# A change to a kernel

A Trainium2 kernel in raw Bass. Each change is traced through the code before it is run; then its result is given, and at the end why.

## The inputs

From the reference program:

~~~python
kernel_name = 'mk_cond_resid_d2_seqx_r2_8d4c5d'
~~~

The reference program's inputs, by name, type and shape:

~~~text
x: float32 [8, 1024, 512]
itok_BxS_0_999: int32 [8, 1024]
itok_BxS_0_4: int32 [8, 1024]
cond_512: float32 [8, 256]
cond_64: float32 [8, 64]
fside_Bx32_0: float32 [8, 32]
mask_BxS_ik0: int32 [8, 1024]
L0_cond_pw_g: float32 [500, 512]
L0_cond_pw_b: float32 [500, 512]
L0_cond_cp_g: float32 [5, 512]
L0_cond_cp_b: float32 [5, 512]
L0_cond_tm_g: float32 [5, 512]
L0_cond_tm_b: float32 [5, 512]
L0_cond_ms_g: float32 [3, 512]
L0_cond_ms_b: float32 [3, 512]
L0_cond_mem_W1: float32 [256, 512]
L0_cond_mem_b1: float32 [512]
L0_cond_mem_W2: float32 [512, 512]
L0_cond_mem_b2: float32 [512]
L0_cond_mem_g: float32 [512]
L0_cond_mem_be: float32 [512]
L0_cond_noi_W1: float32 [64, 512]
L0_cond_noi_b1: float32 [512]
L0_cond_noi_W2: float32 [512, 512]
L0_cond_noi_b2: float32 [512]
L0_cond_noi_g: float32 [512]
L0_cond_noi_be: float32 [512]
L0_cond_res_W1: float32 [32, 512]
L0_cond_res_b1: float32 [512]
L0_cond_res_W2: float32 [512, 512]
L0_cond_res_b2: float32 [512]
L0_cond_res_g: float32 [512]
L0_cond_res_be: float32 [512]
L0_cond_int_W1: float32 [3072, 512]
L0_cond_int_b1: float32 [512]
L0_cond_int_W2: float32 [512, 512]
L0_cond_int_b2: float32 [512]
L0_cond_int_g: float32 [512]
L0_cond_int_be: float32 [512]
L0_cond_aw: float32 [6]
L1_cond_weight: float32 [512, 512]
L1_cond_bias: float32 [512]
L1_cond_affine_w: float32 [512, 256]
L1_cond_affine_b: float32 [512]
~~~

## The kernel

This version passes the check below. Parts that the changes do not touch are left out, as marked.

~~~python
from contextlib import ExitStack
import concourse.bass as bass
from concourse import mybir
F32 = mybir.dt.float32
F32R = mybir.dt.float32r
BF16 = mybir.dt.bfloat16
I32 = mybir.dt.int32
ALU = mybir.AluOpType
ACT = mybir.ActivationFunctionType
AX = mybir.AxisListType
P = 128
D = 512
C = D // P
BATCH, SEQ = 8, 1024
TILES = BATCH * SEQ // P
PER_BATCH = SEQ // P
KINDS, SCALES = 5, 3
ROWS = BATCH + KINDS + SCALES
PARTS = 3
QUAD = 32
TROWS = PARTS * QUAD
EPS = 1e-5
DEMOD_EPS = 1e-8
CLAMP = 256.0
GAIN = 1.0 / 16.0
UNROLL = 2
FIRST = 4
LAST = TILES - 4
def build(nc, x, x_turned, sel, idx_pw, idx_kj, pw_table, kj_table, mlp_x, mlp_w1, mlp_w2, mlp_rows, beta_rows,
          int_w1, int_w2, norm_rows, aw, weight_t, affine_t, affine_b, eye, sel_cmp, out):
    with ExitStack() as ctx:
        def sb(name, shape, dt=F32):
            return ctx.enter_context(nc.sbuf_tensor(name, shape, dt))
        def sem(name):
            return ctx.enter_context(nc.semaphore(name))
        batch_rows_dram = nc.dram_tensor("batch_rows_dram", (BATCH, 2 * D), F32, kind="Internal").ap()
        wname = ("x", "t", "s", "h", "w2", "l1")
        with ExitStack() as before:
            early_hi = {n: before.enter_context(nc.sbuf_tensor(f"early_hi_{n}", [P, C, D], F32))[:] for n in wname}
            raw_w = {n: before.enter_context(nc.sbuf_tensor(f"raw_{n}", [P, C, D], F32))[:] for n in wname}
        w_hi = {n: sb(f"w_hi_{n}", [P, C, D], F32R) for n in wname}
        w_lo = {n: sb(f"w_lo_{n}", [P, C, D], F32R) for n in wname}
        norm_g = sb("norm_g", [P, 4, D])
        ident = sb("ident", [P, P])
        row_table = sb("row_table", [TROWS, D], BF16)
        cmp = sb("cmp", [TROWS, 1])
# ... lines 47 to 49 left out
        half = sb("half", [P, 1])
        batch_rows = sb("batch_rows", [P, 2, 2 * D])
        work = sb("work", [P, 22 * D])
        place = [0]
        def carve(rows):
            a = place[0]
            place[0] += rows * D
            return work[:, a:a + rows * D].rearrange("p (n d) -> p n d", n=rows)
        gb, gk, z = [None, None], [None, None], [None, None]
        gb[0] = carve(2)
# ... lines 60 to 62 left out
        gb[1], xb = carve(2), carve(2)
        hid, vs = carve(1), carve(1)
        place[0] += 2 * D
        x1, yo = carve(2), carve(2)
        assert place[0] == 22 * D
        xt = sb("xt", [P, 2, D])
# ... lines 69 to 76 left out
        ve = {n: sb(f"ve_{n}", [P, 2, 1]) for n in "xau"}
        rs = {n: sb(f"rs_{n}", [P, 2, 1]) for n in "xau"}
        stage = [work[:, (6 + 4 * k) * D:(10 + 4 * k) * D].rearrange("p (c d) -> p c d", c=4) for k in range(4)]
        mlp_w1_in, mlp_w2_in = stage[0], [early_hi[n] for n in ("l1", "w2", "x")]
# ... lines 81 to 83 left out
        affb = stage[0][0:QUAD, 2, :]
        mrows = stage[1][0:TROWS]
        mx = sb("mx", [P, 4, QUAD])
        mh = sb("mh", [TROWS, D])
        mhT = sb("mhT", [P, C, TROWS])
        rowT = sb("rowT", [P, 6, C, ROWS])
        beta = sb("beta", [QUAD, 4, D])
# ... lines 91 to 95 left out
        wsm = soft[:, 3, 0:6]
        pre = ctx.enter_context(nc.psum_tensor("pre", [P, 2, D], F32))
        tb = ctx.enter_context(nc.psum_tensor("tb", [P, 4, D], F32))
        pu = ctx.enter_context(nc.psum_tensor("pu", [P, D], F32))
        py = ctx.enter_context(nc.psum_tensor("py", [P, D], F32))
        table_sum = py[0:ROWS, :]
        ld = {n: sem(f"ld_{n}") for n in (
            "aw", "mx", "mw1", "mrows", "beta", "aff", "affb", "m0", "m1", "m2", "ident", "norm",
            "cmp", "ids", "l1", "w_m", "w_n", "w_r", "w_h", "w_t", "w_s", "w_w2")}
        aw_max, aw_exp, aw_ready = sem("aw_max"), sem("aw_exp"), sem("aw_ready")
        mlp1_mm, mlp1_add, mlp_h, h_tr, hT_ready = (sem(n) for n in ("mlp1_mm", "mlp1_add", "mlp_h", "h_tr", "hT_ready"))
        mlp2_mm = sem("mlp2_mm")
        c_var, c_rs, c_ready, c_tr, rowT_c = (sem(n) for n in ("c_var", "c_rs", "c_ready", "c_tr", "rowT_c"))
        styles_mm, styles_ready, styles_sq, sq_tr, sqT_ready = (
            sem(n) for n in ("styles_mm", "styles_ready", "styles_sq", "sq_tr", "sqT_ready"))
        wt_sq, dco_mm, dco_in, dco_root, dco_ready = (sem(n) for n in ("wt_sq", "dco_mm", "dco_in", "dco_root", "dco_ready"))
        style_stored, dcoef_stored = sem("style_stored"), sem("dcoef_stored")
        beta_tr, rowT_b = sem("beta_tr"), sem("rowT_b")
# ... lines 114 to 120 left out
        x_loaded = [sem(f"x_loaded_{u}") for u in range(2)]
# ... lines 122 to 126 left out
        style_loaded, dcoef_loaded = sem("style_loaded"), sem("dcoef_loaded")
# ... lines 128 to 132 left out
        z_ready, zg_ready, a_ready, zh_ready = sem("z_ready"), sem("zg_ready"), sem("a_ready"), sem("zh_ready")
# ... lines 134 to 139 left out
        hid_ready, u_ready, v_ready, x1_ready, x1s_ready = sem("hid_ready"), sem("u_ready"), sem("v_ready"), sem("x1_ready"), sem("x1s_ready")
        ys_ready, yb_ready, yc_ready, out_ready = sem("ys_ready"), sem("yb_ready"), sem("yc_ready"), sem("out_ready")
        def at_least(eng, s, n):
            if not isinstance(n, int) or n > 0:
                eng.wait_ge(s, n)
        def loaded(eng, sems, t, u):
            eng.wait_ge(sems[u], (t - u) * 8 + 16)
        def apart(eng):
            eng.wait_ge(ld["ident"], 16)
        def value(eng, n):
            return n if isinstance(n, int) else eng.to_reg(n)
        def batch_of(t):
            return t // PER_BATCH
        def batch_slot(t, what):
            b = batch_of(t) % 2
            if isinstance(t, int):
                return batch_rows[:, b, what * D:(what + 1) * D]
            return batch_rows[:].rearrange("p b d -> p (b d)")[:, bass.ds(b * (2 * D) + what * D, D)]
        def iterate(eng, body, between=None):
            for i in range(FIRST):
                body(i, i % 2)
                if i == 0 and between:
                    between()
            with eng.Fori(FIRST, LAST, UNROLL) as i:
                for k in range(UNROLL):
                    body(i + k, k)
            for i in range(LAST, TILES + 2):
                body(i, i % 2)
        def has(t):
            return not isinstance(t, int) or 0 <= t < TILES
        def w1_part(k):
            return int_w1[k * D:(k + 1) * D, :].rearrange("(c p) d -> p c d", p=P)
        block = ctx.enter_context(nc.Block())
        @block.sync
        def _(sp):
            def put(name, place, source):
                sp.dma_start(place, source).then_inc(ld[name], 16)
            def square(w):
                return w.rearrange("(c p) d -> p c d", p=P)
            put("aw", soft[:, 0, 0:6], aw.rearrange("(a k) -> a k", a=1).to_broadcast([P, 6]))
            put("ids", pw_ids[:], idx_pw)
            put("ids", kj_ids[:], idx_kj)
            put("mx", mx[:], mlp_x)
            put("mw1", mlp_w1_in, mlp_w1)
            put("mrows", mrows, mlp_rows)
            put("ident", ident[:], eye)
            put("beta", beta[:], beta_rows)
            put("cmp", cmp[:], sel_cmp)
            sp.dma_start(xt[:, 0, :], x[0:P, :]).then_inc(x_loaded[0], 16)
            sp.dma_start(sel_in[:, 0, :], sel[:, 0:P]).then_inc(sel_loaded[0], 16)
            put("m0", mlp_w2_in[0], square(mlp_w2[0]))
            put("m1", mlp_w2_in[1], square(mlp_w2[1]))
            put("m2", mlp_w2_in[2], square(mlp_w2[2]))
            sp.dma_start(xturn[:, 0, :, :], x_turned[:, 0:P].rearrange("(c p) t -> p c t", p=P)).then_inc(xturn_loaded[0], 16)
            put("w_h", raw_w["h"], w1_part(0))
            sp.wait_ge(mlp1_mm, 1)
            put("aff", aff_raw, affine_t.rearrange("(c p) d -> p c d", p=P))
            put("affb", affb, affine_b)
            put("w_t", raw_w["t"], w1_part(1))
            put("w_m", raw_w["x"], w1_part(2))
# ... lines 200 to 202 left out
            def load(t, u):
                apart(sp)
                at_least(sp, z_ready, t - 1)
                at_least(sp, xb_ready, t - 1)
                sp.dma_start(xt[:, u, :], x[bass.ds(t * P, P), :]).then_inc(x_loaded[u], 16)
                apart(sp)
                at_least(sp, onehot_ready, t - 1)
                sp.dma_start(sel_in[:, u, :], sel[:, bass.ds(t * P, P)]).then_inc(sel_loaded[u], 16)
                apart(sp)
                at_least(sp, lo_ready["x"], t - 1)
                sp.dma_start(xturn[:, u, :, :], x_turned[:, bass.ds(t * P, P)].rearrange("(c p) t -> p c t", p=P)).then_inc(xturn_loaded[u], 16)
            def load_row(b, what, used, arrived):
                apart(sp)
                at_least(sp, used, (b - 1) * PER_BATCH)
                if isinstance(b, int):
                    place = batch_rows[:, b % 2, what * D:(what + 1) * D]
                else:
                    place = batch_rows[:].rearrange("p b d -> p (b d)")[:, bass.ds((b % 2) * (2 * D) + what * D, D)]
                row = batch_rows_dram[bass.ds(b, 1), what * D:(what + 1) * D]
                sp.dma_start(place, row.to_broadcast([P, D])).then_inc(arrived, 16)
            def load_rows(b):
                load_row(b, 0, x1s_ready, style_loaded)
                load_row(b, 1, ys_ready, dcoef_loaded)
            def store(t, u):
                apart(sp)
                sp.wait_ge(out_ready, t + 1)
                sp.dma_start(out[bass.ds(t * P, P), :], yo[:, u, :]).then_inc(out_stored[u], 16)
            load(1, 1)
            put("norm", norm_g[:], norm_rows.rearrange("(a k) d -> a k d", a=1).to_broadcast([P, 4, D]))
# ... lines 232 to 237 left out
            def step(i, u):
                if has(i + 2):
                    load(i + 2, u)
                if has(i - 2):
                    store(i - 2, u)
# ... lines 243 to 257 left out
            for u in range(2):
                sp.wait_ge(out_stored[u], 8 * TILES)
        @block.gpsimd
        def _(pool):
            nc.gpsimd.memset(half[:], -0.5).then_inc(half_set, 1)
            pool.wait_ge(half_set, 1)
            pool.wait_ge(kj_ready, 1)
            pool.wait_ge(ld["ids"], 32)
            def gather(t, u):
                at_least(pool, h_ready, t - 1)
                at_least(pool, turned["h"], t - 1)
                count = value(pool, 2 * t + 2)
                nc.gpsimd.tensor_copy(ids_now[:, u:u + 1], pw_ids[:, bass.ds(t, 1)]).then_inc(ids_copied, 1)
                nc.gpsimd.tensor_copy(ids_now[:, 2 + u:3 + u], kj_index[:, bass.ds(t, 1)]).then_inc(ids_copied, 1)
                apart(pool)
                pool.wait_ge(ids_copied, count)
                pool.indirect_dma_start(gb[u].rearrange("p n d -> p (n d)"), None, pw_table,
                                        bass.IndirectOffsetOnAxis(ids_now[:, u:u + 1], 0)).then_inc(gb_loaded[u], 16)
                pool.indirect_dma_start(gk[u].rearrange("p n d -> p (n d)"), None, kj_table,
                                        bass.IndirectOffsetOnAxis(ids_now[:, 2 + u:3 + u], 0)).then_inc(gk_loaded[u], 16)
            def rstd(n, t, u):
                pool.wait_ge(var_ready[n], t + 1)
                nc.gpsimd.tensor_tensor(rs[n][:, u, :], ve[n][:, u, :], half[:], ALU.pow).then_inc(rstd_ready[n], 1)
            def ahead(f, v):
                rstd("x", f, v)
                pool.wait_ge(z_ready, f + 1)
                loaded(pool, gb_loaded, f, v)
                nc.gpsimd.tensor_tensor(gb[v][:, 0, :], z[v][:, 0, :], gb[v][:, 0, :], ALU.mult).then_inc(zg_ready, 1)
                pool.wait_ge(zg_ready, f + 1)
                nc.gpsimd.tensor_tensor(gb[v][:, 0, :], gb[v][:, 0, :], gb[v][:, 1, :], ALU.add).then_inc(a_ready, 1)
                rstd("a", f, v)
            def add_be(f, v):
                loaded(pool, x_loaded, f, v)
                at_least(pool, x1_ready, f - 1)
                nc.gpsimd.tensor_tensor(xb[:, v, :], xt[:, v, :], norm_g[:, 1, :], ALU.add).then_inc(xb_ready, 1)
            gather(0, 0)
            ahead(0, 0)
            pool.wait_ge(c_var, 1)
            nc.gpsimd.tensor_tensor(rs["u"][0:TROWS, 0, :], ve["u"][0:TROWS, 0, :], half[0:TROWS, :], ALU.pow).then_inc(c_rs, 1)
            pool.wait_ge(c_ready, 1)
            pool.wait_ge(styles_ready, 1)
            gather(1, 1)
            pool.wait_ge(ld["norm"], 16)
            add_be(0, 0)
            def low_w2():
                pool.wait_ge(hi_done["w2"], 1)
                nc.gpsimd.tensor_tensor(w_lo["w2"][:], raw_w["w2"], w_hi["w2"][:].bitcast(F32), ALU.subtract).then_inc(lo_done["w2"], 1)
            def body(i, u):
                f, v = i + 1, 1 - u
                if has(f):
                    ahead(f, v)
                if has(i + 2):
                    gather(i + 2, u)
                if has(i - 1):
                    rstd("u", i - 1, v)
                if has(i - 2):
                    t = i - 2
                    pool.wait_ge(ys_ready, t + 1)
                    nc.gpsimd.tensor_tensor(yo[:, u, :], yo[:, u, :], norm_g[:, 2, :], ALU.add).then_inc(yb_ready, 1)
                    apart(pool)
                    pool.wait_ge(yb_ready, t + 1)
                    nc.gpsimd.tensor_scalar(yo[:, u, :], yo[:, u, :], CLAMP, -CLAMP, ALU.min, ALU.max).then_inc(yc_ready, 1)
                    pool.wait_ge(yc_ready, t + 1)
                    nc.gpsimd.tensor_tensor(yo[:, u, :], yo[:, u, :], x1[:, u, :], ALU.add).then_inc(out_ready, 1)
                if has(i - 1):
                    t = i - 1
                    pool.wait_ge(x1_ready, t + 1)
                    pool.wait_ge(style_loaded, batch_of(t) * 16 + 16)
                    nc.gpsimd.tensor_tensor(vs[:, 0, :], x1[:, v, :], batch_slot(t, 0), ALU.mult).then_inc(x1s_ready, 1)
                if has(f):
                    add_be(f, v)
            iterate(pool, body, low_w2)
        @block.scalar
        def _(act):
            act.wait_ge(aw_max, 1)
            nc.scalar.activation(soft[:, 1, 0:6], soft[:, 0, 0:6], ACT.Exp, bias=soft[:, 2, 0:1]).then_inc(aw_exp, 1)
            act.wait_ge(mlp1_add, 1)
            nc.scalar.activation(mh[:], mh[:], ACT.Silu).then_inc(mlp_h, 1)
            def high(n, scale=None):
                nc.scalar.activation(w_hi[n][:], raw_w[n], ACT.Copy, scale=1.0 if scale is None else scale).then_inc(hi_done[n], 1)
            def split(n, bank, t):
                act.wait_ge(turned[n], t + 1)
                at_least(act, mm_done[n], t)
                nc.scalar.activation(lhs_hi[n][:].rearrange("p c t -> p (c t)"), tb[:, bank, :], ACT.Copy).then_inc(hi_ready[n], 1)
            def split_x(t, u):
                loaded(act, xturn_loaded, t, u)
                at_least(act, mm_done["x"], t)
                nc.scalar.activation(lhs_hi["x"][:], xturn[:, u, :, :], ACT.Copy).then_inc(hi_ready["x"], 1)
            split_x(0, 0)
            act.wait_ge(aw_ready, 1)
            act.wait_ge(ld["w_h"], 16)
            high("h", wsm[:, 0:1])
            act.wait_ge(ld["w_t"], 16)
            high("t", wsm[:, 1:2])
            split("t", 1, 0)
            act.wait_ge(ld["w_m"], 16)
            act.wait_ge(mlp2_mm, 3)
            nc.scalar.activation(wx_part, raw_w["x"], ACT.Copy, scale=wsm[:, 2:3]).then_inc(wm_scaled, 1)
            act.wait_ge(ld["w_s"], 16)
            high("s", wsm[:, 5:6])
            act.wait_ge(wx_sum, 1)
            high("x")
            act.wait_ge(ld["l1"], 16)
            high("l1")
            act.wait_ge(ld["w_w2"], 16)
            high("w2")
            act.wait_ge(table_mm["r"], 1)
            nc.scalar.activation(wt_squares, raw_w["l1"], ACT.Square).then_inc(wt_sq, 1)
            def root():
                act.wait_ge(dco_in, 1)
                nc.scalar.activation(newton, dcoef, ACT.Sqrt).then_inc(dco_root, 1)
            def body(i, u):
                if has(i - 1):
                    split("w2", 0, i - 1)
                if has(i):
                    split("s", 1, i)
                if has(i - 2):
                    split("l1", 2, i - 2)
                if has(i):
                    split("h", 3, i)
                if has(i + 1):
                    split_x(i + 1, 1 - u)
                    split("t", 1, i + 1)
                if has(i):
                    act.wait_ge(mm_done["h"], i + 1)
                    at_least(act, turned["w2"], i)
                    nc.scalar.activation(hid[:, 0, :], pre[:, u, :], ACT.Silu).then_inc(hid_ready, 1)
            iterate(act, body, root)
        @block.vector
        def _(dve):
            steps = [0]
            def link(ins):
                steps[0] += 1
                ins.then_inc(dve_step, 1)
                dve.wait_ge(dve_step, steps[0])
            dve.wait_ge(ld["aw"], 16)
            link(nc.vector.tensor_reduce(soft[:, 2, 1:2], soft[:, 0, 0:6], AX.X, ALU.max))
            nc.vector.tensor_scalar(soft[:, 2, 0:1], soft[:, 2, 1:2], -1.0, None, ALU.mult).then_inc(aw_max, 1)
            dve.wait_ge(aw_exp, 1)
            link(nc.vector.tensor_reduce(soft[:, 2, 2:3], soft[:, 1, 0:6], AX.X, ALU.add))
            link(nc.vector.reciprocal(soft[:, 2, 3:4], soft[:, 2, 2:3]))
            nc.vector.tensor_scalar(wsm, soft[:, 1, 0:6], soft[:, 2, 3:4], None, ALU.mult).then_inc(aw_ready, 1)
            dve.wait_ge(ld["ids"], 32)
            nc.vector.scalar_tensor_tensor(out=kj_index[:], in0=kj_ids[:, 0, :], scalar=float(SCALES), in1=kj_ids[:, 1, :],
                                           op0=ALU.mult, op1=ALU.add).then_inc(kj_ready, 1)
            nc.vector.memset(row_table[:], 0.0)
            link(nc.vector.memset(rowT[:], 0.0))
            dve.wait_ge(mlp1_mm, 1)
            dve.wait_ge(ld["mrows"], 16)
            nc.vector.tensor_tensor(mh[:], tb[0:TROWS, 3, :], mrows[:, 0, :], ALU.add).then_inc(mlp1_add, 1)
            dve.wait_ge(beta_tr, 1)
            dve.wait_ge(aw_ready, 1)
            for k, unit in enumerate((0, 1, 5)):
                src = tb[:, 2, k * C * ROWS:(k + 1) * C * ROWS].rearrange("p (c r) -> p c r", c=C)
                nc.vector.tensor_scalar(rowT[:, unit, :, :], src, wsm[:, unit:unit + 1], None, ALU.mult).then_inc(rowT_b, 1)
            dve.wait_ge(h_tr, 1)
            nc.vector.tensor_copy(mhT[:].rearrange("p c r -> p (c r)"), tb[:, 0, 0:C * TROWS]).then_inc(hT_ready, 1)
            def moments(n, src, t, u):
                count = value(dve, t + 1)
                nc.vector.bn_stats(raw[n][:, u, :], src).then_inc(stats[n], 1)
                apart(dve)
                dve.wait_ge(stats[n], count)
                nc.vector.bn_aggr(mv[n][:, u, :], raw[n][:, u, :]).then_inc(meanvar[n], 1)
                dve.wait_ge(meanvar[n], t + 1)
                nc.vector.tensor_scalar(ve[n][:, u, :], mv[n][:, u, 1:2], EPS, None, ALU.add).then_inc(var_ready[n], 1)
            def low_part(n, bank, t):
                dve.wait_ge(hi_ready[n], t + 1)
                nc.vector.tensor_tensor(lhs_lo[n][:].rearrange("p c t -> p (c t)"), tb[:, bank, :],
                                        lhs_hi[n][:].rearrange("p c t -> p (c t)").bitcast(F32), ALU.subtract).then_inc(lo_ready[n], 1)
            def low_x(t, u):
                dve.wait_ge(hi_ready["x"], t + 1)
                nc.vector.tensor_tensor(lhs_lo["x"][:], xturn[:, u, :, :], lhs_hi["x"][:].bitcast(F32), ALU.subtract).then_inc(lo_ready["x"], 1)
            def normal(f, v):
                dve.wait_ge(rstd_ready["x"], f + 1)
                at_least(dve, zg_ready, f - 1)
                at_least(dve, s_ready, f - 1)
                nc.vector.tensor_scalar(z[v][:, 0, :], xt[:, v, :], mv["x"][:, v, 0:1], rs["x"][:, v, :],
                                        ALU.subtract, ALU.mult).then_inc(z_ready, 1)
            def gated(f, v):
                dve.wait_ge(z_ready, f + 1)
                loaded(dve, gk_loaded, f, v)
                nc.vector.tensor_tensor(gk[v][:, 1, :], z[v][:, 0, :], gk[v][:, 1, :], ALU.mult).then_inc(t_ready, 1)
                nc.vector.tensor_tensor(gk[v][:, 2, :], z[v][:, 0, :], gk[v][:, 2, :], ALU.mult).then_inc(s_ready, 1)
                loaded(dve, sel_loaded, f, v)
                at_least(dve, mm_done["h"], f - 1)
                nc.vector.tensor_scalar(onehot[:, v, :], sel_in[:, v, :], cmp[:, 0:1], None, ALU.is_equal).then_inc(onehot_ready, 1)
            def second_normal(f, v):
                dve.wait_ge(rstd_ready["a"], f + 1)
                nc.vector.tensor_scalar(gb[v][:, 0, :], gb[v][:, 0, :], mv["a"][:, v, 0:1], rs["a"][:, v, :],
                                        ALU.subtract, ALU.mult).then_inc(zh_ready, 1)
                dve.wait_ge(zh_ready, f + 1)
                nc.vector.tensor_tensor(gk[v][:, 0, :], gb[v][:, 0, :], gk[v][:, 0, :], ALU.mult).then_inc(h_ready, 1)
            loaded(dve, x_loaded, 0, 0)
            moments("x", xt[:, 0, :], 0, 0)
            normal(0, 0)
            dve.wait_ge(ld["cmp"], 16)
            gated(0, 0)
            low_x(0, 0)
            dve.wait_ge(a_ready, 1)
            moments("a", gb[0][:, 0, :], 0, 0)
            second_normal(0, 0)
            dve.wait_ge(mlp2_mm, 3)
            link(nc.vector.tensor_tensor(mh[:], tb[0:TROWS, 3, :], mrows[:, 1, :], ALU.add))
            link(nc.vector.bn_stats(raw["u"][0:TROWS, 0, :], mh[:]))
            link(nc.vector.bn_aggr(mv["u"][0:TROWS, 0, :], raw["u"][0:TROWS, 0, :]))
            nc.vector.tensor_scalar(ve["u"][0:TROWS, 0, :], mv["u"][0:TROWS, 0, 1:2], EPS, None, ALU.add).then_inc(c_var, 1)
            dve.wait_ge(c_rs, 1)
            link(nc.vector.tensor_scalar(mh[:], mh[:], mv["u"][0:TROWS, 0, 0:1], rs["u"][0:TROWS, 0, :], ALU.subtract, ALU.mult))
            link(nc.vector.tensor_tensor(mh[:], mh[:], mrows[:, 2, :], ALU.mult))
            nc.vector.tensor_tensor(mh[:], mh[:], mrows[:, 3, :], ALU.add).then_inc(c_ready, 1)
            flat = "p c d -> p (c d)"
            def low(n, scale):
                dve.wait_ge(hi_done[n], 1)
                nc.vector.scalar_tensor_tensor(out=w_lo[n][:].rearrange(flat), in0=raw_w[n].rearrange(flat), scalar=scale,
                                               in1=w_hi[n][:].bitcast(F32).rearrange(flat), op0=ALU.mult, op1=ALU.subtract).then_inc(lo_done[n], 1)
            dve.wait_ge(table_mm["h"], 1)
            low("h", wsm[:, 0:1])
            dve.wait_ge(c_tr, 1)
            for m in range(3):
                src = tb[:, 3, 0:C * TROWS].rearrange("p (c r) -> p c r", c=C)[:, :, QUAD * m:QUAD * m + BATCH]
                nc.vector.tensor_scalar(rowT[:, 2 + m, :, 0:BATCH], src, wsm[:, 2 + m:3 + m], None, ALU.mult).then_inc(rowT_c, 1)
            dve.wait_ge(styles_mm, 1)
            dve.wait_ge(ld["affb"], 16)
            nc.vector.scalar_tensor_tensor(out=style, in0=tb[0:QUAD, 2, :], scalar=GAIN, in1=affb,
                                           op0=ALU.mult, op1=ALU.add).then_inc(styles_ready, 1)
            dve.wait_ge(styles_ready, 1)
            nc.vector.tensor_tensor(dcoef, style, style, ALU.mult).then_inc(styles_sq, 1)
            dve.wait_ge(ld["w_n"], 16)
            dve.wait_ge(wm_scaled, 1)
            nc.vector.scalar_tensor_tensor(out=wx_part.rearrange(flat), in0=wn_in.rearrange(flat), scalar=wsm[:, 3:4],
                                           in1=wx_part.rearrange(flat), op0=ALU.mult, op1=ALU.add).then_inc(wn_added, 1)
            dve.wait_ge(table_mm["t"], 1)
            low("t", wsm[:, 1:2])
            dve.wait_ge(sq_tr, 1)
            nc.vector.tensor_copy(sqT, tb[:, 0, 0:C * QUAD].rearrange("p (c r) -> p c r", c=C)).then_inc(sqT_ready, 1)
            dve.wait_ge(ld["w_r"], 16)
            dve.wait_ge(wn_added, 1)
            dve.wait_ge(table_mm["m"], 1)
            nc.vector.scalar_tensor_tensor(out=raw_w["x"].rearrange(flat), in0=wr_in.rearrange(flat), scalar=wsm[:, 4:5],
                                           in1=wx_part.rearrange(flat), op0=ALU.mult, op1=ALU.add).then_inc(wx_sum, 1)
            low_part("t", 1, 0)
            low("x", 1.0)
# ... lines 500 to 503 left out
            for k in range(PARTS):
# ... lines 505 to 507 left out
                else:
                    link(nc.vector.tensor_copy(part, b1r))
                    link(nc.vector.tensor_copy(mh[0:ROWS, :], part))
                    link(nc.vector.tensor_tensor(b1r, b1r, mh[0:ROWS, :], ALU.subtract))
            dve.wait_ge(ld["norm"], 16)
            def low_l1():
                dve.wait_ge(wt_sq, 1)
                low("l1", 1.0)
            def demod_in():
                low_l1()
                dve.wait_ge(dco_mm, 1)
                nc.vector.tensor_scalar(dcoef, py[0:QUAD, :], DEMOD_EPS, None, ALU.add).then_inc(dco_in, 1)
            def demod_out():
                dve.wait_ge(dco_root, 1)
                r, q = newton, mh[0:QUAD, :]
                link(nc.vector.reciprocal(r, r))
                link(nc.vector.tensor_tensor(q, r, r, ALU.mult))
                link(nc.vector.tensor_tensor(q, q, dcoef, ALU.mult))
                link(nc.vector.tensor_scalar(q, q, -0.5, 1.5, ALU.mult, ALU.add))
                nc.vector.tensor_tensor(dcoef, q, r, ALU.mult).then_inc(dco_ready, 1)
            def body(i, u):
                f, v = i + 1, 1 - u
                if has(f):
                    loaded(dve, x_loaded, f, v)
                    moments("x", xt[:, v, :], f, v)
                if has(i - 1):
                    low_part("w2", 0, i - 1)
                if has(f):
                    normal(f, v)
                if has(i):
                    low_part("s", 1, i)
                if has(f):
                    gated(f, v)
                if has(i - 2):
                    low_part("l1", 2, i - 2)
                if has(i):
                    low_part("h", 3, i)
                if isinstance(i, int) and i == 1:
                    demod_out()
                if has(f):
                    dve.wait_ge(a_ready, f + 1)
                    moments("a", gb[v][:, 0, :], f, v)
                if has(i - 1):
                    t = i - 1
                    dve.wait_ge(mm_done["w2"], t + 1)
                    at_least(dve, turned["l1"], t)
                    nc.vector.tensor_tensor(vs[:, 0, :], pu[:], norm_g[:, 3, :], ALU.add).then_inc(u_ready, 1)
                    dve.wait_ge(u_ready, t + 1)
                    moments("u", vs[:, 0, :], t, v)
                if has(f):
                    second_normal(f, v)
                if has(i - 1):
                    nc.vector.scalar_tensor_tensor(out=vs[:, 0, :], in0=vs[:, 0, :], scalar=mv["u"][:, v, 0:1], in1=norm_g[:, 0, :],
                                                   op0=ALU.subtract, op1=ALU.mult).then_inc(v_ready, 1)
                    dve.wait_ge(rstd_ready["u"], t + 1)
                    dve.wait_ge(v_ready, t + 1)
                    dve.wait_ge(xb_ready, t + 1)
                    at_least(dve, out_ready, t - 1)
                    nc.vector.scalar_tensor_tensor(out=x1[:, v, :], in0=vs[:, 0, :], scalar=rs["u"][:, v, :], in1=xb[:, v, :],
                                                   op0=ALU.mult, op1=ALU.add).then_inc(x1_ready, 1)
                if has(i - 2):
                    t = i - 2
                    dve.wait_ge(mm_done["l1"], t + 1)
                    dve.wait_ge(dcoef_loaded, batch_of(t) * 16 + 16)
                    if not isinstance(t, int) or t >= 2:
                        loaded(dve, out_stored, t - 2, u)
                    nc.vector.tensor_tensor(yo[:, u, :], py[:], batch_slot(t, 1), ALU.mult).then_inc(ys_ready, 1)
                if has(f):
                    low_x(f, v)
                    low_part("t", 1, f)
            iterate(dve, body, demod_in)
        @block.tensor
        def _(pe):
            for n in ("mx", "mw1"):
                pe.wait_ge(ld[n], 16)
            for m, chunks in enumerate(((0, 1), (2,), (3,))):
                for c in chunks:
                    last = pe.matmul(tb[QUAD * m:QUAD * (m + 1), 3, :], mx[:, c, :], stage[0][:, c, :],
                                     start=c == chunks[0], stop=c == chunks[-1])
            last.then_inc(mlp1_mm, 1)
            pe.wait_ge(ld["ident"], 16)
            pe.wait_ge(ld["beta"], 16)
            for k in range(3):
                for c in range(C):
                    at = (k * C + c) * ROWS
                    last = pe.transpose(tb[:, 2, at:at + ROWS], beta[0:ROWS, k, c * P:(c + 1) * P], ident[0:ROWS, 0:ROWS])
            last.then_inc(beta_tr, 1)
            pe.wait_ge(mlp_h, 1)
            for c in range(C):
                last = pe.transpose(tb[:, 0, c * TROWS:(c + 1) * TROWS], mh[:, c * P:(c + 1) * P], ident[0:TROWS, 0:TROWS])
            last.then_inc(h_tr, 1)
            def turn(n, bank, src):
                for c in range(C):
                    last = pe.transpose(tb[:, bank, c * P:(c + 1) * P], src[:, c * P:(c + 1) * P], ident[:])
                last.then_inc(turned[n], 1)
            pe.wait_ge(hT_ready, 1)
            for m in range(3):
                pe.wait_ge(ld[f"m{m}"], 16)
                quad = slice(QUAD * m, QUAD * (m + 1))
                for c in range(C):
                    last = pe.matmul(tb[quad, 3, :], mhT[:, c, quad], mlp_w2_in[m][:, c, :], start=c == 0, stop=c == C - 1)
                last.then_inc(mlp2_mm, 1)
            def table(n, unit, w, first=False, last_one=False):
                pe.wait_ge(ld[f"w_{n}"], 16)
                for c in range(C):
                    last = pe.matmul(table_sum, rowT[:, unit, c, :], w[:, c, :],
                                     start=first and c == 0, stop=last_one and c == C - 1)
                last.then_inc(table_mm[n], 1)
            pe.wait_ge(rowT_b, 3)
            table("h", 0, raw_w["h"], first=True)
            pe.wait_ge(t_ready, 1)
            turn("t", 1, gk[0][:, 1, :])
            pe.wait_ge(ld["aff"], 16)
            for c in range(2):
                last = pe.matmul(tb[0:QUAD, 2, :], mx[:, c, :], aff_raw[:, c, :], start=c == 0, stop=c == 1)
            last.then_inc(styles_mm, 1)
            pe.wait_ge(c_ready, 1)
            for c in range(C):
                last = pe.transpose(tb[:, 3, c * TROWS:(c + 1) * TROWS], mh[:, c * P:(c + 1) * P], ident[0:TROWS, 0:TROWS])
            last.then_inc(c_tr, 1)
            table("t", 1, raw_w["t"])
            pe.wait_ge(rowT_c, 3)
            table("m", 2, raw_w["x"])
            pe.wait_ge(styles_sq, 1)
            for c in range(C):
                last = pe.transpose(tb[:, 0, c * QUAD:(c + 1) * QUAD], dcoef[:, c * P:(c + 1) * P], ident[0:QUAD, 0:QUAD])
            last.then_inc(sq_tr, 1)
            table("s", 5, raw_w["s"])
            table("n", 3, wn_in)
            table("r", 4, wr_in, last_one=True)
            def demod():
                pe.wait_ge(sqT_ready, 1)
                pe.wait_ge(wt_sq, 1)
                for c in range(C):
                    last = pe.matmul(py[0:QUAD, :], sqT[:, c, :], wt_squares[:, c, :], start=c == 0, stop=c == C - 1)
                last.then_inc(dco_mm, 1)
            def unit(n, t, dst, start, stop):
                if isinstance(t, int) and t == 0:
                    pe.wait_ge(lo_done[n], 1)
                passes = ((lhs_hi, w_hi), (lhs_hi, w_lo), (lhs_lo, w_hi))
                for c in range(C):
                    for k, (a, b) in enumerate(passes):
                        last = pe.matmul(dst, a[n][:, c, :], b[n][:, c, :], start=start and c == 0 and k == 0,
                                         stop=stop and c == C - 1 and k == 2)
                last.then_inc(mm_done[n], 1)
            def body(i, u):
                v = 1 - u
                if has(i):
                    at_least(pe, hid_ready, i - 1)
                    pe.wait_ge(lo_ready["x"], i + 1)
                    unit("x", i, pre[:, u, :], True, False)
                if has(i - 1):
                    pe.wait_ge(hid_ready, i)
                    turn("w2", 0, hid[:, 0, :])
                if has(i):
                    pe.wait_ge(s_ready, i + 1)
                    pe.wait_ge(lo_ready["t"], i + 1)
                    turn("s", 1, gk[u][:, 2, :])
                    unit("t", i, pre[:, u, :], False, False)
                if has(i - 2):
                    pe.wait_ge(x1s_ready, i - 1)
                    at_least(pe, lo_ready["l1"], i - 2)
                    turn("l1", 2, vs[:, 0, :])
                if has(i):
                    pe.wait_ge(h_ready, i + 1)
                    at_least(pe, lo_ready["h"], i)
                    turn("h", 3, gk[u][:, 0, :])
                if has(i - 1):
                    pe.wait_ge(lo_ready["w2"], i)
                    at_least(pe, u_ready, i - 1)
                    unit("w2", i - 1, pu[:], True, True)
                if has(i - 2):
                    pe.wait_ge(lo_ready["l1"], i - 1)
                    if isinstance(i, int) and i == 2:
                        pe.wait_ge(dco_in, 1)
                    at_least(pe, ys_ready, i - 2)
                    unit("l1", i - 2, py[:], True, True)
                if has(i):
                    pe.wait_ge(lo_ready["s"], i + 1)
                    unit("s", i, pre[:, u, :], False, False)
                if has(i + 1):
                    pe.wait_ge(t_ready, i + 2)
                    turn("t", 1, gk[v][:, 1, :])
                if has(i):
                    pe.wait_ge(onehot_ready, i + 1)
                    if isinstance(i, int) and i == 0:
                        pe.wait_ge(table_ready, 1)
                    pe.matmul(pre[:, u, :], onehot[:, u, :], row_table[:], start=False, stop=False)
                    pe.wait_ge(lo_ready["h"], i + 1)
                    unit("h", i, pre[:, u, :], False, True)
            iterate(pe, body, demod)
def kernel(**inputs):
# ... lines 700 to 705 left out
    def by_tile(ids):
        return ids.reshape(TILES, P).T
    kinds, scales = a["itok_BxS_0_4"], a["mask_BxS_ik0"]
    sel = np.full((TROWS, BATCH * SEQ), -1, np.int32)
    cmp = np.zeros((TROWS, 1), f32)
    for k in range(PARTS):
# ... lines 712 to 714 left out
        sel[r + BATCH + KINDS:r + ROWS] = scales.reshape(-1)
        cmp[r:r + ROWS, 0] = [*range(BATCH), *range(KINDS), *range(SCALES)]
    mlp_x = np.zeros((P, 4, QUAD), f32)
    mlp_x[:, 0:2, 0:BATCH] = a["cond_512"].T.reshape(2, P, BATCH).transpose(1, 0, 2)
    mlp_x[0:64, 2, 0:BATCH] = a["cond_64"].T
    mlp_x[0:32, 3, 0:BATCH] = a["fside_Bx32_0"].T
    mlp_w1 = np.zeros((P, 4, D), f32)
    mlp_w1[:, 0:2] = g["mem_W1"].reshape(2, P, D).transpose(1, 0, 2)
    mlp_w1[0:64, 2] = g["noi_W1"]
    mlp_w1[0:32, 3] = g["res_W1"]
    mlp_rows = np.zeros((TROWS, 4, D), f32)
    for m, n in enumerate(("mem", "noi", "res")):
        for k, row in enumerate(("b1", "b2", "g", "be")):
            mlp_rows[QUAD * m:QUAD * (m + 1), k] = g[f"{n}_{row}"]
    beta = np.zeros((QUAD, 4, D), f32)
    beta[BATCH:BATCH + KINDS, 0] = g["cp_b"]
    beta[BATCH:BATCH + KINDS, 1] = g["tm_b"]
    beta[BATCH + KINDS:ROWS, 2] = g["ms_b"]
    beta[0:BATCH, 3] = g["int_b1"]
    arrays = {
        "x_in": a["x"].reshape(BATCH * SEQ, D),
        "x_turned": a["x"].reshape(BATCH * SEQ, D).T,
        "sel_ids": sel,
        "idx_pw": by_tile(a["itok_BxS_0_999"]),
        "idx_kj": np.stack([by_tile(kinds), by_tile(scales)], 1),
        "pw_table": np.concatenate([g["pw_g"], g["pw_b"]], 1),
        "kj_table": np.concatenate([np.repeat(g["cp_g"], SCALES, 0), np.repeat(g["tm_g"], SCALES, 0),
                                    np.tile(g["ms_g"], (KINDS, 1))], 1),
        "mlp_x": mlp_x, "mlp_w1": mlp_w1,
        "mlp_w2": np.stack([g["mem_W2"], g["noi_W2"], g["res_W2"]]),
        "mlp_rows": mlp_rows, "beta_rows": beta,
        "int_w1": g["int_W1"], "int_w2": g["int_W2"],
        "norm_rows": np.stack([g["int_g"], g["int_be"], a["L1_cond_bias"], g["int_b2"]]),
        "aw": g["aw"],
        "weight_t": a["L1_cond_weight"].T, "affine_t": a["L1_cond_affine_w"].T,
        "affine_b": np.broadcast_to(a["L1_cond_affine_b"], (QUAD, D)),
# ... lines 751 to 754 left out
    args = [nc.dram_tensor(k, v.shape, mybir.dt.from_np(v.dtype), kind="ExternalInput").ap() for k, v in arrays.items()]
    args.append(nc.dram_tensor("out", (BATCH * SEQ, D), F32, kind="ExternalOutput").ap())
# ... lines 757 to 760 left out
~~~

## The check

Each version is built for the chip and then run in the instruction-level simulator with its race detector on. The run must end, and the outputs must be finite and agree with the reference within bounds. A version can fail by a data race, a semaphore race, a deadlock, NaN or inf, wrong values, a read of memory that it has not written, or a refusal by the build. The simulator fills memory that was never written with NaN and refuses most reads of bytes that still belong to an earlier tile. The race detector takes semaphore waits and drains, with what follows from them, as order. Queue order serves between TensorE's matmuls and transposes, except in the row-tile case below; on another engine it does not order a compute instruction's write after an earlier compute instruction's read, whatever the distance. It also counts as data races, when nothing orders them, two engines on one PSUM bank and 32-partition quadrant, reads included; two matmuls from different row tiles of one tiling mode into one bank and quadrant; and two Pool instructions in which different Q7 cores both read or both write the same 16 partitions, the cores being counted from each operand's start partition. A wait on an engine's compute instruction covers its earlier compute instructions. Most reads of SBUF or PSUM bytes last written under another tensor's name are refused, padding included.

## Change 1, to the kernel above

~~~diff
--- before.py
+++ after.py
@@ -26,7 +26,7 @@
 UNROLL = 2
 FIRST = 4
 LAST = TILES - 4
-def build(nc, x, x_turned, sel, idx_pw, idx_kj, pw_table, kj_table, mlp_x, mlp_w1, mlp_w2, mlp_rows, beta_rows,
+def build(nc, x, x_turned, sel, idx_pw, idx_kj, pw_table, kj_table, mlp_x, mem_w1, noi_w1, res_w1, mlp_w2, mlp_rows, beta_rows,
           int_w1, int_w2, norm_rows, aw, weight_t, affine_t, affine_b, eye, sel_cmp, out):
     with ExitStack() as ctx:
         def sb(name, shape, dt=F32):
@@ -100,7 +100,7 @@
         py = ctx.enter_context(nc.psum_tensor("py", [P, D], F32))
         table_sum = py[0:ROWS, :]
         ld = {n: sem(f"ld_{n}") for n in (
-            "aw", "mx", "mw1", "mrows", "beta", "aff", "affb", "m0", "m1", "m2", "ident", "norm",
+            "aw", "mx", "mem", "noi", "res", "mlp_b1", "mlp_rest", "beta", "aff", "affb", "m0", "m1", "m2", "ident", "norm",
             "cmp", "ids", "l1", "w_m", "w_n", "w_r", "w_h", "w_t", "w_s", "w_w2")}
         aw_max, aw_exp, aw_ready = sem("aw_max"), sem("aw_exp"), sem("aw_ready")
         mlp1_mm, mlp1_add, mlp_h, h_tr, hT_ready = (sem(n) for n in ("mlp1_mm", "mlp1_add", "mlp_h", "h_tr", "hT_ready"))
@@ -167,6 +167,20 @@
                 body(i, i % 2)
         def has(t):
             return not isinstance(t, int) or 0 <= t < TILES
+        def draining(i):
+            return isinstance(i, int) and i >= TILES
+        def style_in(eng, ops, t, u):
+            eng.wait_ge(x1_ready, t + 1)
+            eng.wait_ge(style_loaded, batch_of(t) * 16 + 16)
+            ops.tensor_tensor(vs[:, 0, :], x1[:, u, :], batch_slot(t, 0), ALU.mult).then_inc(x1s_ready, 1)
+        def finish(eng, ops, t, u):
+            eng.wait_ge(ys_ready, t + 1)
+            ops.tensor_tensor(yo[:, u, :], yo[:, u, :], norm_g[:, 2, :], ALU.add).then_inc(yb_ready, 1)
+            apart(eng)
+            eng.wait_ge(yb_ready, t + 1)
+            ops.tensor_scalar(yo[:, u, :], yo[:, u, :], CLAMP, -CLAMP, ALU.min, ALU.max).then_inc(yc_ready, 1)
+            eng.wait_ge(yc_ready, t + 1)
+            ops.tensor_tensor(yo[:, u, :], yo[:, u, :], x1[:, u, :], ALU.add).then_inc(out_ready, 1)
         def w1_part(k):
             return int_w1[k * D:(k + 1) * D, :].rearrange("(c p) d -> p c d", p=P)
         block = ctx.enter_context(nc.Block())
@@ -176,20 +190,23 @@
                 sp.dma_start(place, source).then_inc(ld[name], 16)
             def square(w):
                 return w.rearrange("(c p) d -> p c d", p=P)
+            put("mx", mx[:], mlp_x)
+            put("res", mlp_w1_in[0:32, 3, :], res_w1)
+            put("noi", mlp_w1_in[0:64, 2, :], noi_w1)
+            put("mem", mlp_w1_in[:, 0:2, :], square(mem_w1))
             put("aw", soft[:, 0, 0:6], aw.rearrange("(a k) -> a k", a=1).to_broadcast([P, 6]))
+            put("mlp_b1", mrows[:, 0, :], mlp_rows[:, 0, :])
+            put("ident", ident[:], eye)
+            put("m0", mlp_w2_in[0], square(mlp_w2[0]))
             put("ids", pw_ids[:], idx_pw)
             put("ids", kj_ids[:], idx_kj)
-            put("mx", mx[:], mlp_x)
-            put("mw1", mlp_w1_in, mlp_w1)
-            put("mrows", mrows, mlp_rows)
-            put("ident", ident[:], eye)
+            sp.dma_start(xt[:, 0, :], x[0:P, :]).then_inc(x_loaded[0], 16)
             put("beta", beta[:], beta_rows)
+            put("m1", mlp_w2_in[1], square(mlp_w2[1]))
+            put("mlp_rest", mrows[:, 1:4, :], mlp_rows[:, 1:4, :])
+            put("m2", mlp_w2_in[2], square(mlp_w2[2]))
             put("cmp", cmp[:], sel_cmp)
-            sp.dma_start(xt[:, 0, :], x[0:P, :]).then_inc(x_loaded[0], 16)
             sp.dma_start(sel_in[:, 0, :], sel[:, 0:P]).then_inc(sel_loaded[0], 16)
-            put("m0", mlp_w2_in[0], square(mlp_w2[0]))
-            put("m1", mlp_w2_in[1], square(mlp_w2[1]))
-            put("m2", mlp_w2_in[2], square(mlp_w2[2]))
             sp.dma_start(xturn[:, 0, :, :], x_turned[:, 0:P].rearrange("(c p) t -> p c t", p=P)).then_inc(xturn_loaded[0], 16)
             put("w_h", raw_w["h"], w1_part(0))
             sp.wait_ge(mlp1_mm, 1)
@@ -278,8 +295,10 @@
             def rstd(n, t, u):
                 pool.wait_ge(var_ready[n], t + 1)
                 nc.gpsimd.tensor_tensor(rs[n][:, u, :], ve[n][:, u, :], half[:], ALU.pow).then_inc(rstd_ready[n], 1)
-            def ahead(f, v):
+            def ahead(f, v, between=None):
                 rstd("x", f, v)
+                if between:
+                    between()
                 pool.wait_ge(z_ready, f + 1)
                 loaded(pool, gb_loaded, f, v)
                 nc.gpsimd.tensor_tensor(gb[v][:, 0, :], z[v][:, 0, :], gb[v][:, 0, :], ALU.mult).then_inc(zg_ready, 1)
@@ -291,9 +310,10 @@
                 at_least(pool, x1_ready, f - 1)
                 nc.gpsimd.tensor_tensor(xb[:, v, :], xt[:, v, :], norm_g[:, 1, :], ALU.add).then_inc(xb_ready, 1)
             gather(0, 0)
-            ahead(0, 0)
-            pool.wait_ge(c_var, 1)
-            nc.gpsimd.tensor_tensor(rs["u"][0:TROWS, 0, :], ve["u"][0:TROWS, 0, :], half[0:TROWS, :], ALU.pow).then_inc(c_rs, 1)
+            def rstd_mlps():
+                pool.wait_ge(c_var, 1)
+                nc.gpsimd.tensor_tensor(rs["u"][0:TROWS, 0, :], ve["u"][0:TROWS, 0, :], half[0:TROWS, :], ALU.pow).then_inc(c_rs, 1)
+            ahead(0, 0, rstd_mlps)
             pool.wait_ge(c_ready, 1)
             pool.wait_ge(styles_ready, 1)
             gather(1, 1)
@@ -310,20 +330,10 @@
                     gather(i + 2, u)
                 if has(i - 1):
                     rstd("u", i - 1, v)
-                if has(i - 2):
-                    t = i - 2
-                    pool.wait_ge(ys_ready, t + 1)
-                    nc.gpsimd.tensor_tensor(yo[:, u, :], yo[:, u, :], norm_g[:, 2, :], ALU.add).then_inc(yb_ready, 1)
-                    apart(pool)
-                    pool.wait_ge(yb_ready, t + 1)
-                    nc.gpsimd.tensor_scalar(yo[:, u, :], yo[:, u, :], CLAMP, -CLAMP, ALU.min, ALU.max).then_inc(yc_ready, 1)
-                    pool.wait_ge(yc_ready, t + 1)
-                    nc.gpsimd.tensor_tensor(yo[:, u, :], yo[:, u, :], x1[:, u, :], ALU.add).then_inc(out_ready, 1)
-                if has(i - 1):
-                    t = i - 1
-                    pool.wait_ge(x1_ready, t + 1)
-                    pool.wait_ge(style_loaded, batch_of(t) * 16 + 16)
-                    nc.gpsimd.tensor_tensor(vs[:, 0, :], x1[:, v, :], batch_slot(t, 0), ALU.mult).then_inc(x1s_ready, 1)
+                if has(i - 2) and not draining(i):
+                    finish(pool, nc.gpsimd, i - 2, u)
+                if has(i - 1) and not draining(i):
+                    style_in(pool, nc.gpsimd, i - 1, v)
                 if has(f):
                     add_be(f, v)
             iterate(pool, body, low_w2)
@@ -403,13 +413,8 @@
             nc.vector.memset(row_table[:], 0.0)
             link(nc.vector.memset(rowT[:], 0.0))
             dve.wait_ge(mlp1_mm, 1)
-            dve.wait_ge(ld["mrows"], 16)
+            dve.wait_ge(ld["mlp_b1"], 16)
             nc.vector.tensor_tensor(mh[:], tb[0:TROWS, 3, :], mrows[:, 0, :], ALU.add).then_inc(mlp1_add, 1)
-            dve.wait_ge(beta_tr, 1)
-            dve.wait_ge(aw_ready, 1)
-            for k, unit in enumerate((0, 1, 5)):
-                src = tb[:, 2, k * C * ROWS:(k + 1) * C * ROWS].rearrange("p (c r) -> p c r", c=C)
-                nc.vector.tensor_scalar(rowT[:, unit, :, :], src, wsm[:, unit:unit + 1], None, ALU.mult).then_inc(rowT_b, 1)
             dve.wait_ge(h_tr, 1)
             nc.vector.tensor_copy(mhT[:].rearrange("p c r -> p (c r)"), tb[:, 0, 0:C * TROWS]).then_inc(hT_ready, 1)
             def moments(n, src, t, u):
@@ -450,13 +455,13 @@
             loaded(dve, x_loaded, 0, 0)
             moments("x", xt[:, 0, :], 0, 0)
             normal(0, 0)
-            dve.wait_ge(ld["cmp"], 16)
-            gated(0, 0)
-            low_x(0, 0)
-            dve.wait_ge(a_ready, 1)
-            moments("a", gb[0][:, 0, :], 0, 0)
-            second_normal(0, 0)
+            dve.wait_ge(beta_tr, 1)
+            dve.wait_ge(aw_ready, 1)
+            for k, unit in enumerate((0, 1, 5)):
+                src = tb[:, 2, k * C * ROWS:(k + 1) * C * ROWS].rearrange("p (c r) -> p c r", c=C)
+                nc.vector.tensor_scalar(rowT[:, unit, :, :], src, wsm[:, unit:unit + 1], None, ALU.mult).then_inc(rowT_b, 1)
             dve.wait_ge(mlp2_mm, 3)
+            dve.wait_ge(ld["mlp_rest"], 16)
             link(nc.vector.tensor_tensor(mh[:], tb[0:TROWS, 3, :], mrows[:, 1, :], ALU.add))
             link(nc.vector.bn_stats(raw["u"][0:TROWS, 0, :], mh[:]))
             link(nc.vector.bn_aggr(mv["u"][0:TROWS, 0, :], raw["u"][0:TROWS, 0, :]))
@@ -465,6 +470,12 @@
             link(nc.vector.tensor_scalar(mh[:], mh[:], mv["u"][0:TROWS, 0, 0:1], rs["u"][0:TROWS, 0, :], ALU.subtract, ALU.mult))
             link(nc.vector.tensor_tensor(mh[:], mh[:], mrows[:, 2, :], ALU.mult))
             nc.vector.tensor_tensor(mh[:], mh[:], mrows[:, 3, :], ALU.add).then_inc(c_ready, 1)
+            dve.wait_ge(ld["cmp"], 16)
+            gated(0, 0)
+            low_x(0, 0)
+            dve.wait_ge(a_ready, 1)
+            moments("a", gb[0][:, 0, :], 0, 0)
+            second_normal(0, 0)
             flat = "p c d -> p (c d)"
             def low(n, scale):
                 dve.wait_ge(hi_done[n], 1)
@@ -542,8 +553,6 @@
                     low_part("l1", 2, i - 2)
                 if has(i):
                     low_part("h", 3, i)
-                if isinstance(i, int) and i == 1:
-                    demod_out()
                 if has(f):
                     dve.wait_ge(a_ready, f + 1)
                     moments("a", gb[v][:, 0, :], f, v)
@@ -565,6 +574,8 @@
                     at_least(dve, out_ready, t - 1)
                     nc.vector.scalar_tensor_tensor(out=x1[:, v, :], in0=vs[:, 0, :], scalar=rs["u"][:, v, :], in1=xb[:, v, :],
                                                    op0=ALU.mult, op1=ALU.add).then_inc(x1_ready, 1)
+                    if draining(i):
+                        style_in(dve, nc.vector, t, v)
                 if has(i - 2):
                     t = i - 2
                     dve.wait_ge(mm_done["l1"], t + 1)
@@ -572,26 +583,24 @@
                     if not isinstance(t, int) or t >= 2:
                         loaded(dve, out_stored, t - 2, u)
                     nc.vector.tensor_tensor(yo[:, u, :], py[:], batch_slot(t, 1), ALU.mult).then_inc(ys_ready, 1)
+                    if draining(i):
+                        finish(dve, nc.vector, t, u)
                 if has(f):
                     low_x(f, v)
                     low_part("t", 1, f)
+                if isinstance(i, int) and i == 1:
+                    demod_out()
             iterate(dve, body, demod_in)
         @block.tensor
         def _(pe):
-            for n in ("mx", "mw1"):
+            pe.wait_ge(ld["mx"], 16)
+            for m, n, chunks, rows in ((2, "res", (3,), 32), (1, "noi", (2,), 64), (0, "mem", (0, 1), P)):
                 pe.wait_ge(ld[n], 16)
-            for m, chunks in enumerate(((0, 1), (2,), (3,))):
                 for c in chunks:
-                    last = pe.matmul(tb[QUAD * m:QUAD * (m + 1), 3, :], mx[:, c, :], stage[0][:, c, :],
+                    last = pe.matmul(tb[QUAD * m:QUAD * (m + 1), 3, :], mx[0:rows, c, :], mlp_w1_in[0:rows, c, :],
                                      start=c == chunks[0], stop=c == chunks[-1])
             last.then_inc(mlp1_mm, 1)
             pe.wait_ge(ld["ident"], 16)
-            pe.wait_ge(ld["beta"], 16)
-            for k in range(3):
-                for c in range(C):
-                    at = (k * C + c) * ROWS
-                    last = pe.transpose(tb[:, 2, at:at + ROWS], beta[0:ROWS, k, c * P:(c + 1) * P], ident[0:ROWS, 0:ROWS])
-            last.then_inc(beta_tr, 1)
             pe.wait_ge(mlp_h, 1)
             for c in range(C):
                 last = pe.transpose(tb[:, 0, c * TROWS:(c + 1) * TROWS], mh[:, c * P:(c + 1) * P], ident[0:TROWS, 0:TROWS])
@@ -607,6 +616,12 @@
                 for c in range(C):
                     last = pe.matmul(tb[quad, 3, :], mhT[:, c, quad], mlp_w2_in[m][:, c, :], start=c == 0, stop=c == C - 1)
                 last.then_inc(mlp2_mm, 1)
+            pe.wait_ge(ld["beta"], 16)
+            for k in range(3):
+                for c in range(C):
+                    at = (k * C + c) * ROWS
+                    last = pe.transpose(tb[:, 2, at:at + ROWS], beta[0:ROWS, k, c * P:(c + 1) * P], ident[0:ROWS, 0:ROWS])
+            last.then_inc(beta_tr, 1)
             def table(n, unit, w, first=False, last_one=False):
                 pe.wait_ge(ld[f"w_{n}"], 16)
                 for c in range(C):
@@ -718,10 +733,6 @@
     mlp_x[:, 0:2, 0:BATCH] = a["cond_512"].T.reshape(2, P, BATCH).transpose(1, 0, 2)
     mlp_x[0:64, 2, 0:BATCH] = a["cond_64"].T
     mlp_x[0:32, 3, 0:BATCH] = a["fside_Bx32_0"].T
-    mlp_w1 = np.zeros((P, 4, D), f32)
-    mlp_w1[:, 0:2] = g["mem_W1"].reshape(2, P, D).transpose(1, 0, 2)
-    mlp_w1[0:64, 2] = g["noi_W1"]
-    mlp_w1[0:32, 3] = g["res_W1"]
     mlp_rows = np.zeros((TROWS, 4, D), f32)
     for m, n in enumerate(("mem", "noi", "res")):
         for k, row in enumerate(("b1", "b2", "g", "be")):
@@ -740,7 +751,7 @@
         "pw_table": np.concatenate([g["pw_g"], g["pw_b"]], 1),
         "kj_table": np.concatenate([np.repeat(g["cp_g"], SCALES, 0), np.repeat(g["tm_g"], SCALES, 0),
                                     np.tile(g["ms_g"], (KINDS, 1))], 1),
-        "mlp_x": mlp_x, "mlp_w1": mlp_w1,
+        "mlp_x": mlp_x, "mem_w1": g["mem_W1"], "noi_w1": g["noi_W1"], "res_w1": g["res_W1"],
         "mlp_w2": np.stack([g["mem_W2"], g["noi_W2"], g["res_W2"]]),
         "mlp_rows": mlp_rows, "beta_rows": beta,
         "int_w1": g["int_W1"], "int_w2": g["int_W2"],
~~~

### Trace

1. Hunks in order.
 - The `build` signature: `mlp_w1` becomes `mem_w1, noi_w1, res_w1`.
 - `ld`: `mw1` and `mrows` go; `mem`, `noi`, `res`, `mlp_b1` and `mlp_rest` come.
 - New helpers `draining`, `style_in` (vs, x1, x1s_ready) and `finish` (yo, norm_g, x1, yb_ready, yc_ready, out_ready).
 - SP: loads reordered, mlp_w1 in three pieces into `stage[0]`, mlp_rows in two into `stage[1]`.
 - Pool: the MLP rstd moves between `rstd("x",0,0)` and the z_ready wait; finish and style_in are skipped when draining.
 - DVE prologue: the rowT beta scaling follows `normal(0,0)`; `gated(0,0)` through `second_normal(0,0)` follow c_ready.
 - DVE body: draining calls; `demod_out` goes to the end of i = 1.
 - PE: mlp1 order res, noi, mem with K = 32, 64, 128 into tb bank 3; beta transposes (tb bank 2) after mlp2.
 - Host: arrays split.

2. Host and signature. `arrays` gives mlp_x, mem_w1, noi_w1, res_w1, mlp_w2, the order of the new signature. `square(mem_w1)` takes 256 rows to [128, 2, 512], the same as the old `reshape(2, P, D).transpose(1, 0, 2)`. `mlp_w1_in[0:64, 2, :]` and `[0:32, 3, :]` match the host copies that were removed. Three semaphores more than before is small growth.

3. Do any unwritten bytes of stage[0] get read? Partitions 64..127 of chunk 2 and 32..127 of chunk 3 are no longer zeroed by a load. PE reads `mlp_w1_in[0:rows, c, :]` with rows = 32 for c = 3, 64 for c = 2 and 128 for c = 0, 1, each after its own `ld[n]`. mx beyond those rows is zero and is not read, so the sum is unchanged. Later loads over stage[0] wait `mlp1_mm`, which sits on the last mem matmul and covers the earlier two, since matmuls complete in order.

4. Bank 3 in mlp1. The outputs are partitions 64..95, 32..63 and 0..31, three quadrants of one bank. `first_mm` clears only the quadrants written, so res and noi survive mem's start. All row tiles start at row 0, and no quadrant receives two of them. The output starts 64, 32, 0 are legal column positions.

5. mrows. mlp1_add reads row 0 after `ld["mlp_b1"]`. Rows 1, 2 and 3 are read after `ld["mlp_rest"]`. gather(1,1) and xb, which may overlay stage[1], follow c_ready on Pool; DVE had awaited both loads by then. Ordered.

6. Does the prologue cycle? DVE gives aw_max, aw_ready and kj_ready. PE finishes mlp1, DVE gives mlp1_add, ACT gives mlp_h, PE gives h_tr, DVE gives hT_ready. PE goes on to mlp2 with no further DVE input, then the beta transposes. DVE does moments x(0); Pool, past gather(0,0), gives rstd x, and DVE gives z_ready. DVE waits beta_tr, which PE reaches after mlp2, and gives rowT_b = 3. It then waits mlp2_mm 3 and gives c_var. Pool is at `rstd_mlps`, in front of the z_ready wait, and gives c_rs. DVE gives c_ready, then t_ready in gated. PE: table h, `t_ready`, turn t, aff matmul, c_ready. Pool then gives zg_ready, a_ready and rstd a, and DVE gives h_ready. ACT's `split("t", 1, 0)` waits turned t, which needs only t_ready. `low_x(0,0)` needs split_x(0,0), which ACT issues before that. No cycle.

7. PSUM in the new order. Beta transposes write bank 2; DVE reads it after beta_tr. The aff matmul writes bank 2 after `pe.wait_ge(rowT_b, 3)`. mlp2 writes bank 3 after hT_ready, which follows the mlp1_add read. turn t in bank 1 meets no other user. mh: the Silu result is read by PE's transposes, and DVE rewrites mh after h_tr. The rowT memset was linked before the scaled writes. All close on those waits.

8. Pool drain. i runs 60..65 in the tail. At i = 63 Pool does finish(61) and style_in(62). At i = 64 it does only rstd u(63); at i = 65 nothing. Inside Fori, i is not an int, so `draining` is False and Pool keeps the work, and DVE does not double it.

9. DVE at i = 64, t = 63, v = 1. `at_least(dve, turned["l1"], 63)` precedes the write of vs; turned l1 = 63 follows PE's `x1s_ready` 63, hence Pool's style_in(62). rstd u 64 comes from Pool at i = 64. x1[:,1] is written after out_ready 62, so finish(61) has read that slot. `style_in` waits x1_ready 64 and style_loaded 7*16+16 = 128, then writes vs after its last DVE reader is complete. It makes x1s_ready 64, awaited by PE at i = 65 for tile 63.

10. Can two engines' increments of x1s_ready meet one wait? DVE's 64th follows turned l1 63, which follows Pool's 63rd. Waits for up to 63 are met by Pool alone. yb_ready, yc_ready and out_ready: DVE's 63rd follows its wait on out_ready 62, the last increment of Pool's finish(61). SP's store(61) needs 62, and DVE's increment is strictly after that value. No semaphore race.

11. finish on DVE. i = 64: ys_ready 63, slot 0; out_stored for tile 60 needs (60-0)*8+16 = 496. The three operations are chained by yb_ready 63 and yc_ready 63. x1[:,0] of tile 62 was completed before x1_ready 64 was seen. i = 65: mm_done l1 64, out_stored for tile 61 at slot 1 is 496, then ys, yb, yc, out = 64. SP's stores wait 63 and 64. Could PE block mm_done l1 63? It needs lo_ready l1 63, which DVE issues before the u part at i = 64. Fine.

12. demod_out at the end of i = 1. Before it DVE now needs a_ready 3 and rstd a 3 (Pool `ahead(2)`), mm_done w2 1, rstd u 1 (before Pool's style_in(0), which may wait for the style load), xb_ready 1, hi x 3 and hi t 3. ACT's split t(2) needs PE's turn t(2), which needs t_ready 3 from gated(2), earlier on DVE. None of this needs dco_ready. The first use of dcoef_loaded is at i = 2, after demod_out. Even an SP that waits dco_ready after step 0 has already issued load(2).

13. Would newton, dcoef or mh be overwritten in the interval? mh has no printed user there. The newly interposed writes are gb, vs, x1[:,0], raw/mv/ve u and lhs_lo. The lines placing newton, style and dcoef are left out. If newton lay in x1[:,0] or vs this would be wrong, but nothing printed says so. yo is first written at i = 2, after demod_out.

14. Weighing. No fault is established. The riskiest new access is DVE's write of vs and its increment of x1s_ready in the drain, closed by `at_least(dve, turned["l1"], t)` together with `style_in`'s wait on x1_ready. The residual doubt is the hidden place of newton. The forecast is that the version passes.

Verdict before the run: it passes the check (chance of passing: 82 in 100).

### Result

The version passed the check.

## Why change 1 passed

A near version deadlocked:

~~~text
DeadlockException: Deadlock detected!
simulate(): machine quiescent with 11 timeline(s) still parked — deadlock:
  Core 0: PL waits for DVE, DVE waits for PL.
  The program has branches, so an instruction said to be still to come may never run.
  Core 0: PL is stuck at I-432 (TensorTensor, kernel.py:297): var_ready_a (Sem200) is 0 and must be >= 1. DVE I-1149 (TensorScalarPtr, kernel.py:424) would add 1, but comes 15 instructions after I-1124, where DVE is stuck; 9 more instructions would add to it.
[cut]
~~~

From that version to this one:

~~~diff
--- before.py
+++ after.py
@@ -296,6 +296,8 @@
                 pool.wait_ge(var_ready[n], t + 1)
                 nc.gpsimd.tensor_tensor(rs[n][:, u, :], ve[n][:, u, :], half[:], ALU.pow).then_inc(rstd_ready[n], 1)
-            def ahead(f, v):
+            def ahead(f, v, between=None):
                 rstd("x", f, v)
+                if between:
+                    between()
                 pool.wait_ge(z_ready, f + 1)
                 loaded(pool, gb_loaded, f, v)
@@ -309,7 +311,8 @@
                 nc.gpsimd.tensor_tensor(xb[:, v, :], xt[:, v, :], norm_g[:, 1, :], ALU.add).then_inc(xb_ready, 1)
             gather(0, 0)
-            ahead(0, 0)
-            pool.wait_ge(c_var, 1)
-            nc.gpsimd.tensor_tensor(rs["u"][0:TROWS, 0, :], ve["u"][0:TROWS, 0, :], half[0:TROWS, :], ALU.pow).then_inc(c_rs, 1)
+            def rstd_mlps():
+                pool.wait_ge(c_var, 1)
+                nc.gpsimd.tensor_tensor(rs["u"][0:TROWS, 0, :], ve["u"][0:TROWS, 0, :], half[0:TROWS, :], ALU.pow).then_inc(c_rs, 1)
+            ahead(0, 0, rstd_mlps)
             pool.wait_ge(c_ready, 1)
             pool.wait_ge(styles_ready, 1)
@@ -453,4 +456,9 @@
             moments("x", xt[:, 0, :], 0, 0)
             normal(0, 0)
+            dve.wait_ge(beta_tr, 1)
+            dve.wait_ge(aw_ready, 1)
+            for k, unit in enumerate((0, 1, 5)):
+                src = tb[:, 2, k * C * ROWS:(k + 1) * C * ROWS].rearrange("p (c r) -> p c r", c=C)
+                nc.vector.tensor_scalar(rowT[:, unit, :, :], src, wsm[:, unit:unit + 1], None, ALU.mult).then_inc(rowT_b, 1)
             dve.wait_ge(mlp2_mm, 3)
             dve.wait_ge(ld["mlp_rest"], 16)
@@ -463,9 +471,4 @@
             link(nc.vector.tensor_tensor(mh[:], mh[:], mrows[:, 2, :], ALU.mult))
             nc.vector.tensor_tensor(mh[:], mh[:], mrows[:, 3, :], ALU.add).then_inc(c_ready, 1)
-            dve.wait_ge(beta_tr, 1)
-            dve.wait_ge(aw_ready, 1)
-            for k, unit in enumerate((0, 1, 5)):
-                src = tb[:, 2, k * C * ROWS:(k + 1) * C * ROWS].rearrange("p (c r) -> p c r", c=C)
-                nc.vector.tensor_scalar(rowT[:, unit, :, :], src, wsm[:, unit:unit + 1], None, ALU.mult).then_inc(rowT_b, 1)
             dve.wait_ge(ld["cmp"], 16)
             gated(0, 0)
~~~

The place most easily broken is the prologue handshake between Pool and DVE. DVE now computes the MLP moments before `gated(0, 0)` and `moments("a", ...)`. It gives `c_var`, waits `dve.wait_ge(c_rs, 1)`, and only much later raises `var_ready["a"]`. Pool must therefore give `c_rs` before `rstd("a", f, v)`. `ahead(0, 0, rstd_mlps)` does this: `between()` runs right after `rstd("x", f, v)`, and its wait on `c_var` needs nothing from the later part of `ahead`.

The near version called `ahead(0, 0)` whole and put the `c_var` wait after it. Its message shows PL at the TensorTensor waiting for `var_ready_a` to reach 1, while it is 0. The DVE instruction that would add 1, I-1149, comes 15 instructions after I-1124, where DVE is stuck. The printed part does not name the semaphore of DVE's wait, but says that DVE waits for PL. By the code it is `c_rs`: Pool had already given `rstd_ready["x"]` and `a_ready` and issued the gather behind `gk_loaded`, the only other Pool signals that DVE awaits before `var_ready["a"]`, while the increment of `c_rs` stood behind Pool's `ahead`.

The kernel before the change could keep that Pool order, because DVE ran `moments("a", ...)` before giving `c_var`. Moving the `beta_tr` block does not bear on this cycle. The deciding rule comes from code and message: each engine runs its waits in program order, so two crossed waits never clear.

On a chip. No chip run of this version is shown, and a pass in the simulator leaves that open.

The trace in hindsight. Step 6 decided it: Pool is at `rstd_mlps`, "in front of the z_ready wait", so `c_rs` comes before anything that needs `var_ready["a"]`. Its walk rules out the very cycle of the near version, though step 14 ranked the drain writes as the riskier place.

One list is short: step 13 leaves out, among the writes now made before `demod_out`, those of `moments("a", ...)` to `raw`, `mv` and `ve` of "a", and that of `second_normal` to `gk[v][:, 0, :]`. The conclusions of the other steps hold. Recounted: three semaphores more (two removed, five added), the tail 60..65, `style_loaded` 128, `out_stored` 496 for tiles 60 and 61, and `out_ready` 62 before the write of x1 for tile 63.

Step 13 rested on left-out lines placing `newton` and `dcoef`, step 12 partly on the unseen wait for `dco_ready`, and step 5 on a possible overlay of `stage[1]`. The pass settles these for the simulator's check.

To carry over. When one engine's prologue work is moved ahead of another chain, list its waits and increments in the new order and check that the partner engine gives each awaited increment before it waits for anything the first engine now issues later, also inside helper calls such as `ahead`.
